# A change to a kernel

A Trainium2 kernel in raw Bass. Each change is traced through the code before it is run; then its result is given, and at the end why.

## The inputs

From the reference program:

~~~python
kernel_name = 'mk_gnn_ffn_d1_gnn_r8_44c1ef'
~~~

The reference program's inputs, by name, type and shape:

~~~text
x: float32 [6250, 256]
src: int32 [100000]
dst: int32 [100000]
edge_attr_64: float32 [100000, 64]
L0_gnn_W: float32 [256, 256]
L0_gnn_A: float32 [1, 576]
L0_ffn_Wr: float32 [256, 8]
L0_ffn_br: float32 [8]
L0_ffn_W1: float32 [8, 256, 256]
L0_ffn_b1: float32 [8, 256]
L0_ffn_g1: float32 [8, 256]
L0_ffn_be1: float32 [8, 256]
L0_ffn_m1: float32 [8, 256]
L0_ffn_v1: float32 [8, 256]
L0_ffn_W2: float32 [8, 256, 256]
L0_ffn_b2: float32 [8, 256]
L0_ffn_g2: float32 [8, 256]
L0_ffn_be2: float32 [8, 256]
L0_ffn_m2: float32 [8, 256]
L0_ffn_v2: float32 [8, 256]
L0_ffn_Wo: float32 [8, 256, 256]
L0_ffn_bo: float32 [8, 256]
~~~

## The kernel

This version passes the check below. Parts that the changes do not touch are left out, as marked.

~~~python
from contextlib import ExitStack
# ... lines 2 to 7 stand in the diff
ALU = mybir.AluOpType
ACT = mybir.ActivationFunctionType
# ... lines 10 to 15 stand in the diff
CAP = TILES * 128
ROW = F + 2
KC = F // 128
SPAN = 32
ROWS_D = EDGES // SPAN
PS = 125
CB = 5
# ... lines 23 to 28 stand in the diff
    1: [("nt0", 0)],
    2: [("scores", 0), ("nt1", 0)],
    3: [("nt2", 0), ("colmax", 0)],
# ... lines 32 to 35 left out
    8: [("aggregate", 0), ("nt2", 1), ("colmax", 1)],
# ... lines 37 to 39 left out
    13: [("aggregate", 1)],
# ... lines 41 to 44 left out
    19: [("turn_x", None)],
# ... lines 46 to 48 left out
    23: [("base", None)],
}
SLOTS = 24
def layer_order():
    out = []
    for n in range(EXPERTS + 2):
        for layer, e in ((1, n), (2, n - 1), (3, n - 2)):
            if 0 <= e < EXPERTS:
                out.append((layer, e))
    return out
LAYERS = layer_order()
def gnn_ffn_program(nc, x, src, dst, edge_attr, gnn_W, gnn_A, Wr, br, W1, b1, g1, be1, m1, v1,
                    W2, b2, g2, be2, m2, v2, Wo, bo, out):
    table = nc.dram_tensor("table", (NODES, ROW), F32, kind="Internal").ap()
    dst_rows = dst.rearrange("(r s) -> r s", s=SPAN)
    x_blocks = x.rearrange("(b p) f -> p b f", p=NB)
    table_blocks = table.rearrange("(b p) f -> p b f", p=NB)
    with ExitStack() as ctx:
        def sb(name, shape, dt=F32):
            return ctx.enter_context(nc.sbuf_tensor(name, shape, dt))
        def sem(name):
            return ctx.enter_context(nc.semaphore(name))
        def pair(name):
# ... lines 72 to 139 stand in the diff
        node6 = sb("node6", [NB, 6], BF16)
        spread = sb("spread", [128, TILES, 2])
        logit = sb("logit", [128, TILES])
        score = sb("score", [128, TILES])
# ... lines 144 to 150 stand in the diff
        lnmv = sb("lnmv", [NB, 2, 2])
# ... lines 152 to 169 stand in the diff
        p_mix = bank("p_mix")
        p_l1 = bank("p_l1")
        p_l2 = bank("p_l2")
        p_l3 = bank("p_l3")
        l_gnn = sem("l_gnn")
        l_dst = sem("l_dst")
# ... lines 176 to 181 stand in the diff
        awide_ready = sem("awide_ready")
        u_done = sem("u_done")
        gw_copied = sem("gw_copied")
        counts_ready = sem("counts_ready")
        counts_summed = sem("counts_summed")
        row_ready = sem("row_ready")
        window_loaded = sem("window_loaded")
# ... lines 189 to 194 left out
        bn_cols_ready = sem("bn_cols_ready")
        stats_ready = sem("stats_ready")
        std_ready = sem("std_ready")
        rstd_ready = sem("rstd_ready")
        table_rows = sem("table_rows")
        table_dots = sem("table_dots")
# ... lines 201 to 207 stand in the diff
        mine_ready = sem("mine_ready")
        colmax_ready = sem("colmax_ready")
        colmax_turned = sem("colmax_turned")
        node_ready = sem("node_ready")
        spread_done = sem("spread_done")
        score_ready = sem("score_ready")
# ... lines 214 to 219 stand in the diff
        projected = sem("projected")
        x1_ready = sem("x1_ready")
        moments_ready = sem("moments_ready")
# ... lines 223 to 228 stand in the diff
        r_exp_ready = sem("r_exp_ready")
        r_w_ready = sem("r_w_ready")
        w_turned = sem("w_turned")
        wT_ready = sem("wT_ready")
# ... lines 233 to 240 stand in the diff
        out_stored = sem("out_stored")
# ... lines 242 to 248 stand in the diff
                        experts(i - 1, *LAYERS[s])
# ... lines 250 to 255 stand in the diff
            group(GROUPS, False, True)
# ... lines 257 to 267 stand in the diff
            sp.dma_start(wr[:], Wr.rearrange("(c p) e -> p c e", p=128)).then_inc(l_small, 16)
            sp.dma_start(br_row[:], br.rearrange("(o e) -> o e", o=1)).then_inc(l_small, 16)
            sp.dma_start(bo_sb[:], bo).then_inc(l_small, 16)
            def store_rows(c, q, last=False):
                sp.wait_ge(table_dots, c + 1)
# ... lines 273 to 279 stand in the diff
                store_rows(CHUNKS - 2 + q, q, last=True)
            sp.wait_ge(starts_ready, 1)
            def load_edges(i, q):
                first = sp.value_load(starts[0:1, bass.ds(i * 2 + q, 1)], min_val=0, max_val=EDGES - CAP)
                for t, of in ((src_t, src), (dst_t, dst)):
# ... lines 285 to 291 stand in the diff
            def next_loads(i):
                for q in range(2):
                    sp.wait_ge(gathered[q], i * (16 * TILES))
# ... lines 295 to 307 stand in the diff
                store_out(i - 2)
            store_out(GROUPS - 2)
            store_out(GROUPS - 1)
            sp.wait_ge(out_stored, 16 * (GROUPS + 1))
        @block.gpsimd
        def _(pool):
            nc.gpsimd.memset(ones[:], 1.0)
            nc.gpsimd.memset(ident[:], 0.0)
# ... lines 316 to 341 stand in the diff
                        bass.IndirectOffsetOnAxis(ap=src_t[:, q, j:j + 1].bitcast(U32), axis=0)).then_inc(gathered[q], 16)
            for q in range(2):
                gather(0, q)
            with pool.Fori(1, GROUPS) as i:
# ... lines 346 to 348 left out
        def _(act):
            act.nop().then_inc(h1_ready, 1)
            act.nop().then_inc(h2_ready, 1)
            act.nop().then_inc(out_stored, 16)
            act.wait_ge(consts_ready, 1)
            act.wait_ge(l_bn, 160)
            for l in range(2):
                last = nc.scalar.activation(bn_tmp[:, l, :], bn_in[:, 5 * l + 4, :], ACT.Sqrt, bias=eps_bn[0:EXPERTS * KC, :])
            last.then_inc(bn_var_ready, 1)
            def table_chunk(c, q):
# ... lines 359 to 361 left out
                wait(act, table_stored[q], (c - q) * 8)
                for b in range(CB):
                    last = nc.scalar.activation(tr[:, q, b, 0:F], xc[:, q, b, :], ACT.Identity,
                                                bias=nmr[:, q, b:b + 1], scale=rstd[:, q, b:b + 1])
# ... lines 366 to 368 left out
            with act.Fori(1, CHUNKS // 2) as i:
                for q in range(2):
                    table_chunk(i * 2 + q, q)
            def attention(i, what, q):
                b = i * 2 + (q or 0)
                if what in ("nt0", "nt1", "nt2"):
                    r = int(what[2])
                    lo, hi = NT_ROUNDS[r]
                    act.wait_ge(nt_done, b * 3 + r + 1)
                    if r == 0:
                        wait(act, spread_done, b)
                    nc.scalar.activation(mine_T[:, lo:hi, :].rearrange("p j e -> p (j e)"),
                                         p_nt[(r) % 2][0:NB, 0:(hi - lo) * 128], ACT.Copy, bias=1.0, scale=-1.0).then_inc(mine_ready, 1)
                elif what == "weights":
# ... lines 383 to 388 stand in the diff
                elif what == "moments":
                    act.wait_ge(moments_ready, i + 1)
# ... lines 391 to 397 stand in the diff
                        last = nc.scalar.activation(r_exp[:, z, :], p_mix[0:NB, z * EXPERTS:(z + 1) * EXPERTS], ACT.Exp,
                                                    bias=r_negmax[:, z:z + 1], accum_out=r_sum[:, z:z + 1])
# ... lines 400 to 419 stand in the diff
        def _(v):
            V = nc.vector
# ... lines 422 to 428 stand in the diff
                    V.bn_stats(st6[:, q, b, :], xc[:, q, b, :])
                v.drain()
                for b in range(CB):
                    last = V.bn_aggr(mv[:, q, b, :], st6[:, q, b, :])
                last.then_inc(stats_ready, 1)
            def scale(c, q):
                v.wait_ge(std_ready, c + 1)
                V.reciprocal(rstd[:, q, :], std[:, q, :])
                v.drain()
                V.scalar_tensor_tensor(out=nmr[:, q, :], in0=mv[:, q, :, 0], scalar=-1.0, in1=rstd[:, q, :],
                                       op0=ALU.mult, op1=ALU.mult).then_inc(rstd_ready, 1)
# ... lines 440 to 448 stand in the diff
                V.tensor_copy(sdst[:, bass.ds(c * CB, CB)], dots[:, q, 1, :])
# ... lines 450 to 464 stand in the diff
            V.tensor_copy(row_i[:], row_f[:]).then_inc(row_ready, 1)
# ... lines 466 to 480 stand in the diff
                V.tensor_tensor(bn_rows[:, 2 * l + 1, :], bn_in[:, 5 * l, :], bn_in[:, 5 * l + 3, :], ALU.subtract)
                v.drain()
                V.tensor_tensor(bn_rows[:, 2 * l + 1, :], bn_rows[:, 2 * l + 1, :], bn_rows[:, 2 * l, :], ALU.mult)
                v.drain()
                last = V.tensor_tensor(bn_rows[:, 2 * l + 1, :], bn_rows[:, 2 * l + 1, :], bn_in[:, 5 * l + 2, :], ALU.add)
            last.then_inc(bn_rows_ready, 1)
            v.wait_ge(start_turned, 1)
            V.tensor_copy(starts[:], p_att[0:1, 64:64 + BLOCKS]).then_inc(starts_ready, 1)
            v.wait_ge(bn_turned, 1)
            V.tensor_copy(bn_cols.rearrange("p n k -> p (n k)"), p_l3[:, 0:4 * EXPERTS * KC]).then_inc(bn_cols_ready, 1)
            dot_rows(0, 0)
            with v.Fori(0, CHUNKS // 2 - 1) as i:
                for q in (1, 0):
                    c = i * 2 + (1 if q else 2)
                    scale(c, q)
                    stats(c + 1, 1 - q)
                    dot_rows(c, q)
            scale(CHUNKS - 1, 1)
# ... lines 499 to 502 left out
            V.tensor_tensor(sdst_r[:], sdst[:], sdst3[:, :, 0], ALU.subtract)
# ... lines 504 to 506 left out
            V.tensor_tensor(sdst_r[:], sdst_r[:], sdst3[:, :, 1], ALU.subtract)
            v.drain()
            V.tensor_copy(sdst3[:, :, 2], sdst_r[:])
# ... lines 510 to 533 stand in the diff
                    V.tensor_copy(node6[:, 0:3], sdst3[:, bass.ds(b, 1), :].rearrange("p o k -> p (o k)"))
                    v.drain()
                    V.tensor_tensor(node_t[:, 1:2], node_t[:, 0:1], sdst[:, bass.ds(b, 1)], ALU.add)
                    v.drain()
                    V.scalar_tensor_tensor(out=node_t[:, 2:3], in0=node_t[:, 1:2], scalar=ALPHA, in1=node_t[:, 1:2],
                                           op0=ALU.mult, op1=ALU.max)
# ... lines 540 to 542 left out
                    V.tensor_tensor(node_t[:, 3:4], node_t[:, 2:3], node6[:, 3:4], ALU.subtract)
# ... lines 544 to 546 left out
                    V.tensor_tensor(node6[:, 5:6], node_t[:, 3:4], node6[:, 4:5], ALU.subtract).then_inc(node_ready, 1)
                elif what == "spread":
                    v.wait_ge(spread_done, b + 1)
                    V.tensor_reduce(spread[:], p_att[:, 128:128 + 6 * TILES].rearrange("p (j v k) -> p j v k", v=2, k=3),
                                    AX.X, ALU.add)
                    v.drain()
                    V.tensor_tensor(logit[:], t_edge[:, q, :], spread[:, :, 0], ALU.add)
                    v.drain()
                    V.scalar_tensor_tensor(out=score[:], in0=logit[:], scalar=ALPHA, in1=logit[:], op0=ALU.mult, op1=ALU.max)
                    v.drain()
                    V.tensor_tensor(logit[:], score[:], spread[:, :, 1], ALU.subtract)
                    v.drain()
                    V.tensor_scalar(score[:], logit[:], 0.0, None, ALU.min).then_inc(score_ready, 1)
# ... lines 560 to 580 stand in the diff
                        V.bn_stats(ln6[:, z, :], x1[:, z, :])
                    v.drain()
                    for z in range(2):
                        last = V.bn_aggr(lnmv[:, z, :], ln6[:, z, :])
                    last.then_inc(moments_ready, 1)
                elif what == "normalise":
                    v.wait_ge(lnstd_ready, i + 1)
                    wait(v, x_turned, i)
                    V.reciprocal(lnr[:], lnstd[:])
                    v.drain()
# ... lines 591 to 596 stand in the diff
                                    negate=True).then_inc(negmax_ready, 1)
                elif what == "gates":
                    v.wait_ge(r_exp_ready, i + 1)
                    V.reciprocal(r_inv[:], r_sum[:])
                    v.drain()
                    for z in range(2):
                        last = V.tensor_scalar(r_w[:, z, :], r_exp[:, z, :], r_inv[:, z:z + 1], None, ALU.mult)
                    last.then_inc(r_w_ready, 1)
# ... lines 605 to 626 stand in the diff
            pe.wait_ge(consts_ready, 1)
            pe.wait_ge(l_gnn, 48)
            for k in range(KC):
                for c in range(KC):
                    o = (k * KC + c) * 128
                    last = T.transpose(p_l1[:, o:o + 128], gw[:, c, k * 128:(k + 1) * 128], ident[:])
            last.then_inc(gwT_done, 1)
            pe.wait_ge(awide_ready, 1)
            for s in range(2):
                for c in range(KC):
                    last = T.matmul(p_l2[:, s * F:(s + 1) * F], a_wide[:, s * KC + c, :], gw[:, c, :],
                                    start=(c == 0), stop=(c == KC - 1))
            last.then_inc(u_done, 1)
            pe.wait_ge(counts_ready, 1)
            T.matmul(p_att[0:BLOCKS, 0:1], below_n[:], ones[0:PS, 0:1], start=True, stop=True).then_inc(counts_summed, 1)
# ... lines 642 to 648 stand in the diff
            pe.wait_ge(gw_copied, 1)
# ... lines 650 to 656 stand in the diff
                    r = int(what[2])
                    lo, hi = NT_ROUNDS[r]
                    if r == 0:
                        pe.wait_ge(other_ready[q], i + 1)
                        wait(pe, mine_ready, b * 3)
# ... lines 662 to 668 stand in the diff
                    wait(pe, score_ready, b)
                    T.transpose(p_att[0:NB, 0:128], colmax[:], ident[:]).then_inc(colmax_turned, 1)
                elif what == "spread":
                    pe.wait_ge(mine_ready, b * 3 + 3)
                    pe.wait_ge(node_ready, b + 1)
                    for j in range(TILES):
                        last = T.matmul(p_att[:, 128 + 6 * j:134 + 6 * j], mine_T[:, j, :], node6[:], start=True, stop=True)
                    last.then_inc(spread_done, 1)
                elif what == "aggregate":
                    pe.wait_ge(wgt_ready, b + 1)
                    wait(pe, agg_ready, b)
                    for j in range(TILES):
                        last = T.matmul(p_agg[0:NB, 0:F + 1], wgt[:, j, :], rows[:, q, j, 0:F + 1], start=(j == 0), stop=(j == TILES - 1))
                    last.then_inc(agg_done, 1)
                elif what == "turn":
                    pe.wait_ge(agg_ready, b + 1)
                    if q == 0:
                        wait(pe, base_ready, i)
# ... lines 687 to 693 stand in the diff
                    for c in range(KC):
                        last = T.matmul(p_mix[0:NB, F:2 * F], aggT[:, c, :], gwT[:, c, :], start=(c == 0), stop=(c == KC - 1))
                    last.then_inc(projected, 1)
                elif what == "turn_x":
                    pe.wait_ge(xn_ready, i + 1)
                    pe.wait_ge(x1_ready, i * 2 + 2)
                    for c in range(KC):
                        for z in range(2):
                            o = (c * 2 + z) * NB
                            last = T.transpose(p_mix[:, o:o + NB], xn[:, z, c * 128:(c + 1) * 128], ident[0:NB, 0:NB])
                    last.then_inc(x_turned, 1)
                elif what == "route":
                    pe.wait_ge(xT_ready, i + 1)
# ... lines 707 to 713 stand in the diff
                    pe.wait_ge(r_w_ready, i + 1)
                    for z in range(2):
                        last = T.transpose(p_mix[0:EXPERTS, z * NB:(z + 1) * NB], r_w[:, z, :], ident[0:NB, 0:NB])
                    last.then_inc(w_turned, 1)
                elif what == "base":
                    pe.wait_ge(wT_ready, i + 1)
                    for z in range(2):
                        last = T.matmul(p_mix[0:NB, z * F:(z + 1) * F], r_wT[:, z * NB:(z + 1) * NB], bo_sb[:], start=True, stop=True)
                    last.then_inc(bias_done, 1)
            def experts(g, layer, e):
                n = g * EXPERTS + e
# ... lines 725 to 751 stand in the diff
        'L0_ffn_g1', 'L0_ffn_be1', 'L0_ffn_m1', 'L0_ffn_v1', 'L0_ffn_W2', 'L0_ffn_b2', 'L0_ffn_g2', 'L0_ffn_be2',
        'L0_ffn_m2', 'L0_ffn_v2', 'L0_ffn_Wo', 'L0_ffn_bo']
def kernel(**inputs):
# ... lines 755 to 763 left out
    out = nc.dram_tensor("out_dram", (NODES, F), F32, kind="ExternalOutput").ap()
# ... lines 765 to 767 left out
~~~

## The check

Each version is built for the chip and then run in the instruction-level simulator with its race detector on. The run must end, and the outputs must be finite and agree with the reference within bounds. A version can fail by a data race, a semaphore race, a deadlock, NaN or inf, wrong values, a read of memory that it has not written, or a refusal by the build. The simulator fills memory that was never written with NaN and refuses most reads of bytes that still belong to an earlier tile.

## Change 1, to the kernel above

~~~diff
--- before.py
+++ after.py
@@ -2,6 +2,7 @@
 import concourse.bass as bass
 from concourse import mybir
 F32 = mybir.dt.float32
+F32R = mybir.dt.float32r
 BF16 = mybir.dt.bfloat16
 I32 = mybir.dt.int32
 U32 = mybir.dt.uint32
@@ -10,6 +11,7 @@
 AX = mybir.AxisListType
 NODES, EDGES, F, EDIM, EXPERTS = 6250, 100000, 256, 64, 8
 NB = 125
+NB_HALF = (NB + 1) // 2
 BLOCKS = NODES // NB
 GROUPS = BLOCKS // 2
 TILES = 17
@@ -23,6 +25,9 @@
 CHUNKS = BLOCKS // CB
 ALPHA, LN_EPS, BN_EPS = 0.2, 1e-5, 1e-3
 FAR = 1e30
+HI, LO = 0, 1
+STAGED = 6
+PRODUCTS = ((HI, HI), (HI, LO), (LO, HI))
 NT_ROUNDS = [(0, 6), (6, 12), (12, 17)]
 STEPS = {
     0: [("edges", 0)],
@@ -72,68 +77,55 @@
             return [sem(f"{name}{q}") for q in range(2)]
         def bank(name, dt=F32):
             return ctx.enter_context(nc.psum_tensor(name, [128, 2048 // (2 if dt == BF16 else 4)], dt))
-        w1 = sb("w1", [128, EXPERTS * KC, F])
-        w2 = sb("w2", [128, EXPERTS * KC, F])
-        wo = sb("wo", [128, EXPERTS * KC, F])
-        gw = sb("gw", [128, KC, F])
+        w1 = sb("w1", [128, 2, EXPERTS * KC, F], F32R)
+        w2 = sb("w2", [128, 2, EXPERTS * KC, F], F32R)
+        wo = sb("wo", [128, 2, EXPERTS * KC, F], F32R)
         gwT = sb("gwT", [128, KC, F])
         a_cols = sb("a_cols", [128, 2 * KC])
-        a_wide = sb("a_wide", [128, 2 * KC, 128])
         a_e = sb("a_e", [128, EDIM])
-        u_rows = sb("u_rows", [128, 2, F])
         wr = sb("wr", [128, KC, EXPERTS])
         br_row = sb("br_row", [1, EXPERTS])
         bo_sb = sb("bo_sb", [EXPERTS, F])
-        bn_in = sb("bn_in", [EXPERTS * KC, 10, 128])
-        bn_tmp = sb("bn_tmp", [EXPERTS * KC, 2, 128])
-        bn_rows = sb("bn_rows", [EXPERTS * KC, 4, 128])
         bn_cols = sb("bn_cols", [128, 4, EXPERTS * KC])
         ident = sb("ident", [128, 128])
         ident_b = sb("ident_b", [128, 128], BF16)
         ones = sb("ones", [128, 128])
         eps_ln = sb("eps_ln", [128, 1])
         eps_bn = sb("eps_bn", [128, 1])
-        dst_all = sb("dst_all", [PS, EDGES // PS], I32)
         bound_row_i = sb("bound_row_i", [128, BLOCKS], I32)
         bound_row = sb("bound_row", [128, BLOCKS])
         bound_col_i = sb("bound_col_i", [BLOCKS, 1], I32)
         bound_col = sb("bound_col", [BLOCKS, 1])
-        below = sb("below", [PS, BLOCKS, EDGES // PS // SPAN])
         below_n = sb("below_n", [PS, BLOCKS])
         row_f = sb("row_f", [BLOCKS, 1])
         row_i = sb("row_i", [BLOCKS, 1], I32)
-        window = sb("window", [BLOCKS, SPAN], I32)
-        in_row = sb("in_row", [BLOCKS, SPAN])
         in_row_n = sb("in_row_n", [BLOCKS, 1])
         start_col = sb("start_col", [BLOCKS, 1])
         starts = sb("starts", [1, BLOCKS], I32)
-        st6 = sb("st6", [NB, 2, CB, 6])
         mv = sb("mv", [NB, 2, CB, 2])
         std = sb("std", [NB, 2, CB])
         rstd = sb("rstd", [NB, 2, CB])
         nmr = sb("nmr", [NB, 2, CB])
         dots = sb("dots", [NB, 2, 2, CB])
-        junk = sb("junk", [NB, 2, F])
         sdst = sb("sdst", [NB, BLOCKS])
         sdst_r = sb("sdst_r", [NB, BLOCKS])
         sdst3 = sb("sdst3", [NB, BLOCKS, 3], BF16)
-        ids_i = sb("ids_i", [128, 2 * NB], I32)
-        ids = sb("ids", [128, 2, NB])
-        two_blocks = sb("two_blocks", [128, NB])
+        node_ids = sb("node_ids", [128, NB, TILES], BF16)
+        block_base = sb("block_base", [128, 2])
+        two_blocks = sb("two_blocks", [128, 1])
+        dst_l = sb("dst_l", [128, TILES], BF16)
         src_t = sb("src_t", [128, 2, TILES], I32)
         dst_t = sb("dst_t", [128, 2, TILES], I32)
         attr = sb("attr", [128, 2, TILES, EDIM])
-        x_in = sb("x_in", [NB, 2, F])
         rows = sb("rows", [128, 2, TILES, ROW])
         early = rows.rearrange("p q j f -> p (q j f)")
         XC, TR = 2 * CB * F, 2 * CB * ROW
         xc = early[0:NB, 0:XC].rearrange("p (q b f) -> p q b f", q=2, b=CB)
         tr = early[0:NB, XC:XC + TR].rearrange("p (q b f) -> p q b f", q=2, b=CB)
-        prod = sb("prod", [128, TILES, EDIM])
         s_edge = sb("s_edge", [128, TILES])
         t_edge = sb("t_edge", [128, 2, TILES])
-        other = sb("other", [128, 2, TILES, NB], BF16)
-        masked = sb("masked", [128, TILES, NB])
+        other = sb("other", [128, 2, NB, TILES], BF16)
+        masked = sb("masked", [128, NB_HALF, TILES])
         colmax = sb("colmax", [128, NB])
         mine_T = sb("mine_T", [NB, TILES, 128], BF16)
         node_t = sb("node_t", [NB, 4])
@@ -144,7 +136,6 @@
         ex = sb("ex", [128, TILES])
         wgt = sb("wgt", [128, TILES, NB])
         den = sb("den", [NB, 2])
-        agg = sb("agg", [NB, F])
         aggT = sb("aggT", [128, KC, NB])
         x1 = sb("x1", [NB, 2, F])
         ln6 = sb("ln6", [NB, 2, 6])
@@ -152,18 +143,38 @@
         lnstd = sb("lnstd", [NB, 2])
         lnr = sb("lnr", [NB, 2])
         xn = sb("xn", [NB, 2, F])
-        xT = sb("xT", [128, KC, 2 * NB])
+        xT = sb("xT", [128, 2, KC, 2 * NB], F32R)
         r_negmax = sb("r_negmax", [NB, 2])
         r_exp = sb("r_exp", [NB, 2, EXPERTS])
         r_sum = sb("r_sum", [NB, 2])
         r_inv = sb("r_inv", [NB, 2])
         r_w = sb("r_w", [NB, 2, EXPERTS])
-        r_wT = sb("r_wT", [EXPERTS, 2 * NB])
+        r_wT = aggT.rearrange("p c n -> p (c n)")[0:EXPERTS, :]
         gate = sb("gate", [NB, 2, EXPERTS])
-        base = sb("base", [NB, 2, F])
-        h1 = sb("h1", [128, 2, KC, 2 * NB])
-        h2 = sb("h2", [128, 2, KC, 2 * NB])
+        agg = base = xn
+        h1 = sb("h1", [128, 2, 2, KC, 2 * NB], F32R)
+        h2 = sb("h2", [128, 2, 2, KC, 2 * NB], F32R)
+        h_mem = sb("h_mem", [128, 2, 512])
+        h_full = h_mem[:, :, 0:KC * 2 * NB].rearrange("p l (c n) -> p l c n", c=KC)
         acc = sb("acc", [NB, 2, F])
+        gw = h_mem[:, 0, :].rearrange("p (c f) -> p c f", c=KC)
+        a_wide = h_mem[:, 1, :].rearrange("p (k n) -> p k n", k=2 * KC)
+        junk = xn
+        w_staged = early[:, XC + TR:XC + TR + STAGED * KC * F].rearrange("p (n c f) -> p n c f", n=STAGED, c=KC)
+        ids_i = early[:, XC + TR:XC + TR + NB * TILES].bitcast(I32)
+        R = EXPERTS * KC
+        wgt_mem = wgt.rearrange("p j n -> p (j n)")
+        bn = wgt_mem[0:R, 0:16 * 128].rearrange("p (k n) -> p k n", n=128)
+        bn_in, bn_tmp, bn_rows = bn[:, 0:10], bn[:, 10:12], bn[:, 12:16]
+        st6 = wgt_mem[0:NB, 16 * 128:16 * 128 + 12 * CB].rearrange("p (q b k) -> p q b k", q=2, k=6)
+        masked_mem = masked.rearrange("p n j -> p (n j)")
+        SAMPLES = EDGES // PS // SPAN
+        HALF = BLOCKS * SAMPLES // 2
+        below = masked_mem[0:PS, 0:HALF].bitcast(BF16).rearrange("p (b n) -> p b n", b=BLOCKS)
+        window = masked_mem[0:BLOCKS, HALF:HALF + SPAN].bitcast(I32)
+        in_row = masked_mem[0:BLOCKS, HALF + SPAN:HALF + 2 * SPAN]
+        dst_all = mine_T.rearrange("p j e -> p (j e)")[0:PS, 0:2 * EDGES // PS].bitcast(I32)
+        u_rows = acc
         p_agg = bank("p_agg")
         p_nt = [bank("p_nt0", BF16), bank("p_nt1", BF16)]
         p_att = bank("p_att")
@@ -176,6 +187,8 @@
         l_bn = sem("l_bn")
         l_small = sem("l_small")
         l_w = sem("l_w")
+        w_hi_ready = sem("w_hi_ready")
+        w_split = sem("w_split")
         l_x = pair("l_x")
         consts_ready = sem("consts_ready")
         gwT_done = sem("gwT_done")
@@ -201,7 +214,7 @@
         table_stored = pair("table_stored")
         edges_loaded = pair("edges_loaded")
         x_loaded = pair("x_loaded")
-        ids_ready = pair("ids_ready")
+        products_ready = pair("products_ready")
         gathered = pair("gathered")
         other_ready = pair("other_ready")
         nt_done = sem("nt_done")
@@ -214,6 +227,7 @@
         exp_ready = sem("exp_ready")
         wgt_ready = sem("wgt_ready")
         agg_done = sem("agg_done")
+        den_ready = sem("den_ready")
         agg_ready = sem("agg_ready")
         agg_turned = sem("agg_turned")
         aggT_ready = sem("aggT_ready")
@@ -223,6 +237,7 @@
         lnstd_ready = sem("lnstd_ready")
         xn_ready = sem("xn_ready")
         x_turned = sem("x_turned")
+        xT_hi_ready = sem("xT_hi_ready")
         xT_ready = sem("xT_ready")
         routed = sem("routed")
         negmax_ready = sem("negmax_ready")
@@ -233,8 +248,12 @@
         bias_done = sem("bias_done")
         base_ready = sem("base_ready")
         l1_done = sem("l1_done")
+        h1_full = sem("h1_full")
+        h1_hi_ready = sem("h1_hi_ready")
         h1_ready = sem("h1_ready")
         l2_done = sem("l2_done")
+        h2_full = sem("h2_full")
+        h2_hi_ready = sem("h2_hi_ready")
         h2_ready = sem("h2_ready")
         l3_done = sem("l3_done")
         y_added = sem("y_added")
@@ -242,7 +261,7 @@
         def wait(eng, semaphore, value):
             if not isinstance(value, int) or value > 0:
                 eng.wait_ge(semaphore, value)
-        def over_groups(eng, attention, experts, slots=True):
+        def over_groups(eng, attention, experts, last_expert=None):
             def group(i, attend, expert):
                 for s in range(SLOTS):
                     if expert:
@@ -250,6 +269,8 @@
                     if attend:
                         for what, q in STEPS.get(s, []):
                             attention(i, what, q)
+                if expert and last_expert:
+                    last_expert(i - 1)
             group(0, True, False)
             with eng.Fori(1, GROUPS) as i:
                 group(i, True, True)
@@ -257,11 +278,11 @@
         block = ctx.enter_context(nc.Block())
         @block.sync
         def _(sp):
-            sp.dma_start(gw[:], gnn_W.rearrange("(c p) f -> p c f", p=128)).then_inc(l_gnn, 16)
+            sp.dma_start(gw, gnn_W.rearrange("(c p) f -> p c f", p=128)).then_inc(l_gnn, 16)
             sp.dma_start(a_cols[:], gnn_A[0, 0:2 * F].rearrange("(c p) -> p c", p=128), allow_slow_non_contiguous=True).then_inc(l_gnn, 16)
             sp.dma_start(a_e[:], gnn_A[0:1, 2 * F:2 * F + EDIM].broadcast_to([128, EDIM])).then_inc(l_gnn, 16)
             sp.dma_start(xc[:, 0], x_blocks[:, 0:CB, :]).then_inc(l_x[0], 16)
-            sp.dma_start(dst_all[:], dst.rearrange("(p n) -> p n", p=PS)).then_inc(l_dst, 16)
+            sp.dma_start(dst_all, dst.rearrange("(p n) -> p n", p=PS)).then_inc(l_dst, 16)
             sp.dma_start(xc[:, 1], x_blocks[:, CB:2 * CB, :]).then_inc(l_x[1], 16)
             for n, a in enumerate((b1, g1, be1, m1, v1, b2, g2, be2, m2, v2)):
                 sp.dma_start(bn_in[:, n, :], a.rearrange("e (c p) -> (e c) p", p=128)).then_inc(l_bn, 16)
@@ -273,7 +294,12 @@
                 sp.dma_start(table_blocks[:, bass.ds(c * CB, CB), :], tr[:, q]).then_inc(table_stored[q], 16)
                 if not last:
                     sp.dma_start(xc[:, q], x_blocks[:, bass.ds(c * CB + 2 * CB, CB), :]).then_inc(l_x[q], 16)
+            sp.wait_ge(consts_ready, 1)
             with sp.Fori(0, CHUNKS // 2 - 1) as i:
+                sp.wait_ge(w_split, i * STAGED)
+                for n in range(STAGED):
+                    w, k = (W1, W2, Wo)[n % 3], n // 3
+                    sp.dma_start(w_staged[:, n], w[bass.ds(i * 2 + k, 1)].rearrange("e (c p) f -> p (e c) f", p=128)).then_inc(l_w, 16)
                 for q in range(2):
                     store_rows(i * 2 + q, q)
             for q in range(2):
@@ -285,7 +311,7 @@
                     sp.dma_start(t[:, q, :], of[bass.ds(first, CAP)].rearrange("(p j) -> p j", j=TILES)).then_inc(edges_loaded[q], 16)
                 sp.dma_start(attr[:, q], edge_attr[bass.ds(first, CAP), :].rearrange("(p j) d -> p j d", j=TILES)).then_inc(edges_loaded[q], 16)
             def load_x(i, q):
-                sp.dma_start(x_in[:, q, :], x[bass.ds(i * (2 * NB) + q * NB, NB), :]).then_inc(x_loaded[q], 16)
+                sp.dma_start(x1[:, q, :], x[bass.ds(i * (2 * NB) + q * NB, NB), :]).then_inc(x_loaded[q], 16)
             def store_out(g):
                 sp.wait_ge(y_added, g * EXPERTS + EXPERTS + 1)
                 sp.dma_start(out[bass.ds(g * (2 * NB), 2 * NB), :].rearrange("(q p) f -> p q f", p=NB), acc[:]).then_inc(out_stored, 16)
@@ -295,13 +321,12 @@
                     sp.wait_ge(other_ready[q], i)
                     load_edges(i, q)
                 for q in range(2):
-                    sp.wait_ge(x1_ready, i * 2 - 1 + q)
+                    if q == 0:
+                        sp.wait_ge(base_ready, i)
                     load_x(i, q)
             for q in range(2):
                 load_edges(0, q)
                 load_x(0, q)
-            for t, w in ((w1, W1), (w2, W2), (wo, Wo)):
-                sp.dma_start(t[:], w.rearrange("e (c p) f -> p (e c) f", p=128)).then_inc(l_w, 16)
             next_loads(1)
             with sp.Fori(2, GROUPS) as i:
                 next_loads(i)
@@ -316,26 +341,40 @@
             nc.gpsimd.memset(eps_ln[:], LN_EPS)
             nc.gpsimd.memset(eps_bn[:], BN_EPS)
             nc.gpsimd.memset(two_blocks[:], float(2 * NB))
+            for q in range(2):
+                nc.gpsimd.memset(block_base[:, q:q + 1], float(NB * q - 2 * NB))
             nc.gpsimd.iota(bound_row_i[:], pattern=[[NB, BLOCKS]], base=0, channel_multiplier=0)
             nc.gpsimd.iota(bound_col_i[:], pattern=[[0, 1]], base=0, channel_multiplier=NB)
-            nc.gpsimd.iota(ids_i[:], pattern=[[1, 2 * NB]], base=0, channel_multiplier=0)
+            nc.gpsimd.iota(ids_i, pattern=[[1, NB], [0, TILES]], base=0, channel_multiplier=0)
             pool.drain()
             nc.gpsimd.affine_select(out=ident[:], in_=ident[:], compare_op=ALU.not_equal, fill=1.0, base=0,
                                     pattern=[[-1, 128]], channel_multiplier=1)
             nc.gpsimd.tensor_copy(bound_row[:], bound_row_i[:])
             nc.gpsimd.tensor_copy(bound_col[:], bound_col_i[:])
-            nc.gpsimd.tensor_scalar(ids.rearrange("p q n -> p (q n)"), ids_i[:], float(-2 * NB), None, ALU.add)
+            nc.gpsimd.tensor_copy(node_ids.rearrange("p n j -> p (n j)"), ids_i)
             pool.drain()
             nc.gpsimd.tensor_copy(ident_b[:], ident[:]).then_inc(consts_ready, 1)
+            def split_weights(i):
+                for n in range(STAGED):
+                    pool.wait_ge(l_w, i * (16 * STAGED) + 16 * STAGED)
+                    w, k = (w1, w2, wo)[n % 3], n // 3
+                    e = bass.ds(i * (2 * KC) + k * KC, KC)
+                    nc.gpsimd.tensor_copy(w[:, HI, e], w_staged[:, n]).then_inc(w_hi_ready, 1)
+                    pool.wait_ge(w_hi_ready, i * STAGED + n + 1)
+                    nc.gpsimd.tensor_tensor(w[:, LO, e], w_staged[:, n], w[:, HI, e].bitcast(F32), ALU.subtract).then_inc(w_split, 1)
             pool.wait_ge(row_ready, 1)
-            nc.gpsimd.indirect_dma_start(window[:], None, dst_rows, bass.IndirectOffsetOnAxis(ap=row_i[:].bitcast(U32), axis=0)).then_inc(window_loaded, 16)
+            nc.gpsimd.indirect_dma_start(window, None, dst_rows, bass.IndirectOffsetOnAxis(ap=row_i[:].bitcast(U32), axis=0)).then_inc(window_loaded, 16)
+            with pool.Fori(0, EXPERTS // 2) as i:
+                split_weights(i)
             for q in range(2):
                 pool.wait_ge(table_stored[q], 16 * (CHUNKS // 2))
             def gather(i, q):
                 wait(pool, other_ready[q], i)
+                pool.wait_ge(edges_loaded[q], i * 48 + 48)
+                nc.gpsimd.tensor_tensor(block_base[:, q:q + 1], block_base[:, q:q + 1], two_blocks[:], ALU.add)
                 wait(pool, agg_done, i * 2 + q - 1)
-                pool.wait_ge(edges_loaded[q], i * 48 + 48)
-                nc.gpsimd.tensor_tensor(ids[:, q, :], ids[:, q, :], two_blocks[:], ALU.add).then_inc(ids_ready[q], 1)
+                nc.gpsimd.tensor_tensor(attr[:, q], attr[:, q], a_e[:].unsqueeze(1).broadcast_to([128, TILES, EDIM]),
+                                        ALU.mult).then_inc(products_ready[q], 1)
                 for j in range(TILES):
                     nc.gpsimd.indirect_dma_start(
                         rows[:, q, j, :], None, table,
@@ -383,6 +422,10 @@
                     act.wait_ge(score_ready, b + 1)
                     wait(act, wgt_ready, b)
                     nc.scalar.activation(ex[:], score[:], ACT.Exp).then_inc(exp_ready, 1)
+                elif what == "aggregate":
+                    act.wait_ge(den_ready, b + 1)
+                    wait(act, agg_turned, b)
+                    nc.scalar.activation(agg[:, q, :], p_agg[0:NB, 0:F], ACT.Copy, scale=den[:, 1:2]).then_inc(agg_ready, 1)
                 elif what == "turn":
                     act.wait_ge(agg_turned, b + 1)
                     nc.scalar.activation(aggT.rearrange("p c n -> p (c n)"), p_mix[:, 0:KC * NB], ACT.Copy).then_inc(aggT_ready, 1)
@@ -391,7 +434,7 @@
                     nc.scalar.activation(lnstd[:], lnmv[:, :, 1], ACT.Sqrt, bias=eps_ln[0:NB, :]).then_inc(lnstd_ready, 1)
                 elif what == "turn_x":
                     act.wait_ge(x_turned, i + 1)
-                    nc.scalar.activation(xT.rearrange("p c n -> p (c n)"), p_mix[:, 0:KC * 2 * NB], ACT.Copy).then_inc(xT_ready, 1)
+                    nc.scalar.activation(xT[:, HI].rearrange("p c n -> p (c n)"), p_mix[:, 0:KC * 2 * NB], ACT.Copy).then_inc(xT_hi_ready, 1)
                 elif what == "route":
                     act.wait_ge(negmax_ready, i + 1)
                     for z in range(2):
@@ -400,20 +443,22 @@
                     last.then_inc(r_exp_ready, 1)
                 elif what == "turn_w":
                     act.wait_ge(w_turned, i + 1)
-                    nc.scalar.activation(r_wT[:], p_mix[0:EXPERTS, 0:2 * NB], ACT.Copy).then_inc(wT_ready, 1)
+                    nc.scalar.activation(r_wT, p_mix[0:EXPERTS, 0:2 * NB], ACT.Copy).then_inc(wT_ready, 1)
             def experts(g, layer, e):
                 n = g * EXPERTS + e
                 if layer == 3:
                     return
-                done, bank_, h, ready = ((l1_done, p_l1, h1, h1_ready), (l2_done, p_l2, h2, h2_ready))[layer - 1]
+                done, bank_, h, full, hi_ready, lo_ready = ((l1_done, p_l1, h1, h1_full, h1_hi_ready, h1_ready),
+                                                            (l2_done, p_l2, h2, h2_full, h2_hi_ready, h2_ready))[layer - 1]
+                act.wait_ge(lo_ready, n + 1)
                 act.wait_ge(done, n + 1)
-                if False:
-                    act.wait_ge(bn_cols_ready, 1)
                 for m in range(KC):
                     k = e * KC + m
-                    last = nc.scalar.activation(h[:, e % 2, m, :], bank_[:, m * 2 * NB:(m + 1) * 2 * NB], ACT.Relu,
+                    last = nc.scalar.activation(h_full[:, layer - 1, m, :], bank_[:, m * 2 * NB:(m + 1) * 2 * NB], ACT.Relu,
                                                 bias=bn_cols[:, 2 * layer - 1, k:k + 1], scale=bn_cols[:, 2 * layer - 2, k:k + 1])
-                last.then_inc(ready, 1)
+                last.then_inc(full, 1)
+                act.wait_ge(full, n + 1)
+                nc.scalar.activation(h[:, e % 2, HI], h_full[:, layer - 1], ACT.Copy).then_inc(hi_ready, 1)
             act.wait_ge(bn_cols_ready, 1)
             over_groups(act, attention, experts)
         @block.vector
@@ -422,7 +467,7 @@
             v.nop().then_inc(y_added, 1)
             V.memset(tr[:, :, :, F:F + 1], 1.0)
             v.wait_ge(l_gnn, 48)
-            V.tensor_copy(a_wide[:], a_cols[:].unsqueeze(2).broadcast_to([128, 2 * KC, 128])).then_inc(awide_ready, 1)
+            V.tensor_copy(a_wide, a_cols[:].unsqueeze(2).broadcast_to([128, 2 * KC, 128])).then_inc(awide_ready, 1)
             def stats(c, q):
                 v.wait_ge(l_x[q], (c - q) * 8 + 16)
                 for b in range(CB):
@@ -440,9 +485,9 @@
             def dot_rows(c, q):
                 v.wait_ge(table_rows, c + 1)
                 for b in range(CB):
-                    V.tensor_tensor_reduce(junk[:, 0, :], tr[:, q, b, 0:F], u_rows[0:NB, 0, :], 1.0, 0.0, ALU.mult, ALU.add,
+                    V.tensor_tensor_reduce(junk[:, 0, :], tr[:, q, b, 0:F], u_rows[:, 0, :], 1.0, 0.0, ALU.mult, ALU.add,
                                            dots[:, q, 0, b:b + 1])
-                    V.tensor_tensor_reduce(junk[:, 1, :], tr[:, q, b, 0:F], u_rows[0:NB, 1, :], 1.0, 0.0, ALU.mult, ALU.add,
+                    V.tensor_tensor_reduce(junk[:, 1, :], tr[:, q, b, 0:F], u_rows[:, 1, :], 1.0, 0.0, ALU.mult, ALU.add,
                                            dots[:, q, 1, b:b + 1])
                     v.drain()
                 V.tensor_copy(tr[:, q, :, F + 1], dots[:, q, 0, :]).then_inc(table_dots, 1)
@@ -450,15 +495,14 @@
             stats(0, 0)
             v.wait_ge(l_dst, 16)
             v.wait_ge(consts_ready, 1)
-            n_s = EDGES // PS // SPAN
-            V.tensor_tensor(below[:], dst_all.rearrange("p (n s) -> p n s", s=SPAN)[:, :, 0].unsqueeze(1).broadcast_to([PS, BLOCKS, n_s]),
-                            bound_row[0:PS, :].unsqueeze(2).broadcast_to([PS, BLOCKS, n_s]), ALU.is_lt)
-            v.drain()
-            V.tensor_reduce(below_n[:], below[:], AX.X, ALU.add).then_inc(counts_ready, 1)
+            V.tensor_tensor(below, dst_all.rearrange("p (n s) -> p n s", s=SPAN)[:, :, 0].unsqueeze(1).broadcast_to([PS, BLOCKS, SAMPLES]),
+                            bound_row[0:PS, :].unsqueeze(2).broadcast_to([PS, BLOCKS, SAMPLES]), ALU.is_lt)
+            v.drain()
+            V.tensor_reduce(below_n[:], below, AX.X, ALU.add).then_inc(counts_ready, 1)
             v.wait_ge(gwT_done, 1)
             V.tensor_copy(gwT.rearrange("p c f -> p (c f)"), p_l1[:, :]).then_inc(gw_copied, 1)
             v.wait_ge(u_done, 1)
-            V.tensor_copy(u_rows.rearrange("p s f -> p (s f)"), p_l2[:, :])
+            V.tensor_copy(u_rows.rearrange("p s f -> p (s f)"), p_l2[0:NB, :])
             v.wait_ge(counts_summed, 1)
             V.tensor_scalar(row_f[:], p_att[0:BLOCKS, 0:1], -1.0, 0.0, ALU.add, ALU.max)
             v.drain()
@@ -466,15 +510,15 @@
             scale(0, 0)
             stats(1, 1)
             v.wait_ge(window_loaded, 16)
-            V.tensor_scalar(in_row[:], window[:], bound_col[:, 0:1], None, ALU.is_lt)
-            v.drain()
-            V.tensor_reduce(in_row_n[:], in_row[:], AX.X, ALU.add)
+            V.tensor_scalar(in_row, window, bound_col[:, 0:1], None, ALU.is_lt)
+            v.drain()
+            V.tensor_reduce(in_row_n[:], in_row, AX.X, ALU.add)
             v.drain()
             V.scalar_tensor_tensor(out=start_col[:], in0=row_f[:], scalar=float(SPAN), in1=in_row_n[:], op0=ALU.mult, op1=ALU.add)
             v.drain()
             V.tensor_scalar(start_col[:], start_col[:], float(EDGES - CAP), None, ALU.min).then_inc(start_ready, 1)
             v.wait_ge(bn_var_ready, 1)
-            V.reciprocal(bn_tmp[:], bn_tmp[:])
+            V.reciprocal(bn_tmp, bn_tmp)
             v.drain()
             for l in range(2):
                 V.tensor_tensor(bn_rows[:, 2 * l, :], bn_in[:, 5 * l + 1, :], bn_tmp[:, l, :], ALU.mult)
@@ -510,24 +554,26 @@
             def attention(i, what, q):
                 b = i * 2 + (q or 0)
                 if what == "edges":
-                    v.drain()
-                    v.wait_ge(edges_loaded[q], i * 48 + 48)
-                    V.tensor_tensor(prod[:], attr[:, q], a_e[:].unsqueeze(1).broadcast_to([128, TILES, EDIM]), ALU.mult)
-                    v.drain()
-                    V.tensor_reduce(s_edge[:], prod[:], AX.X, ALU.add)
-                    v.wait_ge(ids_ready[q], i + 1)
+                    v.wait_ge(products_ready[q], i + 1)
+                    V.tensor_scalar(dst_l[:], dst_t[:, q, :], block_base[:, q:q + 1], None, ALU.subtract)
+                    V.tensor_reduce(s_edge[:], attr[:, q], AX.X, ALU.add)
+                    v.drain()
                     wait(v, nt_done, (b - 1) * 3)
-                    V.tensor_tensor(other[:, q], dst_t[:, q, :].unsqueeze(2).broadcast_to([128, TILES, NB]),
-                                    ids[:, q, :].unsqueeze(1).broadcast_to([128, TILES, NB]), ALU.not_equal).then_inc(other_ready[q], 1)
+                    V.tensor_tensor(other[:, q], dst_l[:].unsqueeze(1).broadcast_to([128, NB, TILES]), node_ids[:],
+                                    ALU.not_equal).then_inc(other_ready[q], 1)
                 elif what == "scores":
-                    v.drain()
+                    v.wait_ge(other_ready[q], i + 1)
                     v.wait_ge(gathered[q], i * (16 * TILES) + 16 * TILES)
                     V.tensor_tensor(t_edge[:, q, :], rows[:, q, :, F + 1], s_edge[:], ALU.add)
                     v.drain()
-                    V.scalar_tensor_tensor(out=masked[:], in0=other[:, q], scalar=-FAR,
-                                           in1=t_edge[:, q, :].unsqueeze(2).broadcast_to([128, TILES, NB]), op0=ALU.mult, op1=ALU.add)
-                    v.drain()
-                    V.tensor_reduce(colmax[:], masked.rearrange("p j n -> p n j"), AX.X, ALU.max).then_inc(colmax_ready, 1)
+                    for lo, hi in ((0, NB_HALF), (NB_HALF, NB)):
+                        V.scalar_tensor_tensor(out=masked[:, 0:hi - lo], in0=other[:, q, lo:hi], scalar=-FAR,
+                                               in1=t_edge[:, q, :].unsqueeze(1).broadcast_to([128, hi - lo, TILES]), op0=ALU.mult, op1=ALU.add)
+                        v.drain()
+                        last = V.tensor_reduce(colmax[:, lo:hi], masked[:, 0:hi - lo], AX.X, ALU.max)
+                        if lo == 0:
+                            v.drain()
+                    last.then_inc(colmax_ready, 1)
                 elif what == "nodemax":
                     v.wait_ge(colmax_turned, b + 1)
                     V.tensor_reduce(node_t[:, 0:1], p_att[0:NB, 0:128], AX.X, ALU.max)
@@ -560,21 +606,18 @@
                 elif what == "weights":
                     v.wait_ge(exp_ready, b + 1)
                     wait(v, agg_done, b)
-                    V.scalar_tensor_tensor(out=wgt[:], in0=other[:, q], scalar=0.0,
+                    V.scalar_tensor_tensor(out=wgt[:], in0=other[:, q].rearrange("p n j -> p j n"), scalar=0.0,
                                            in1=ex[:].unsqueeze(2).broadcast_to([128, TILES, NB]),
                                            op0=ALU.is_equal, op1=ALU.mult).then_inc(wgt_ready, 1)
                 elif what == "aggregate":
                     v.wait_ge(agg_done, b + 1)
-                    wait(v, agg_turned, b)
                     V.tensor_scalar(den[:, 0:1], p_agg[0:NB, F:F + 1], 1e-30, None, ALU.max)
                     v.drain()
-                    V.reciprocal(den[:, 1:2], den[:, 0:1])
-                    v.drain()
-                    V.tensor_scalar(agg[:], p_agg[0:NB, 0:F], den[:, 1:2], None, ALU.mult).then_inc(agg_ready, 1)
+                    V.reciprocal(den[:, 1:2], den[:, 0:1]).then_inc(den_ready, 1)
                 elif what == "project":
                     v.wait_ge(projected, b + 1)
                     v.wait_ge(x_loaded[q], i * 16 + 16)
-                    V.tensor_tensor(x1[:, q, :], p_mix[0:NB, F:2 * F], x_in[:, q, :], ALU.add).then_inc(x1_ready, 1)
+                    V.tensor_tensor(x1[:, q, :], p_mix[0:NB, F:2 * F], x1[:, q, :], ALU.add).then_inc(x1_ready, 1)
                 elif what == "moments":
                     v.drain()
                     for z in range(2):
@@ -591,6 +634,10 @@
                     for z in range(2):
                         last = V.tensor_scalar(xn[:, z, :], x1[:, z, :], lnmv[:, z, 0:1], lnr[:, z:z + 1], ALU.subtract, ALU.mult)
                     last.then_inc(xn_ready, 1)
+                elif what == "turn_x":
+                    v.wait_ge(xT_hi_ready, i + 1)
+                    V.tensor_tensor(xT[:, LO].rearrange("p c n -> p (c n)"), p_mix[:, 0:KC * 2 * NB],
+                                    xT[:, HI].rearrange("p c n -> p (c n)").bitcast(F32), ALU.subtract).then_inc(xT_ready, 1)
                 elif what == "route":
                     v.wait_ge(routed, i + 1)
                     V.tensor_reduce(r_negmax[:], p_mix[0:NB, 0:2 * EXPERTS].rearrange("p (q e) -> p q e", q=2), AX.X, ALU.max,
@@ -605,22 +652,29 @@
                 elif what == "base":
                     v.wait_ge(bias_done, i + 1)
                     V.tensor_tensor(base[:], p_mix[0:NB, :].rearrange("p (q f) -> p q f", q=2), x1[:], ALU.add).then_inc(base_ready, 1)
-            def experts(g, layer, e):
-                if layer != 3:
+            def add_layer(g, layer, e):
+                n = g * EXPERTS + e
+                if layer < 3:
+                    h, hi_ready, ready = ((h1, h1_hi_ready, h1_ready), (h2, h2_hi_ready, h2_ready))[layer - 1]
+                    v.wait_ge(hi_ready, n + 1)
+                    V.tensor_tensor(h[:, e % 2, LO], h_full[:, layer - 1], h[:, e % 2, HI].bitcast(F32), ALU.subtract).then_inc(ready, 1)
                     return
-                n = g * EXPERTS + e
                 if e == 0:
-                    v.drain()
                     V.tensor_copy(gate[:], r_w[:])
-                v.drain()
-                if e == 0:
+                    v.drain()
                     v.wait_ge(out_stored, g * 16 + 16)
                 v.wait_ge(l3_done, n + 1)
                 for z in range(2):
                     last = V.scalar_tensor_tensor(out=acc[:, z, :], in0=p_l3[0:NB, z * F:(z + 1) * F], scalar=gate[:, z, e:e + 1],
                                                   in1=(base if e == 0 else acc)[:, z, :], op0=ALU.mult, op1=ALU.add)
                 last.then_inc(y_added, 1)
-            over_groups(v, attention, experts)
+            def experts(g, layer, e):
+                s = LAYERS.index((layer, e))
+                if s > 0:
+                    add_layer(g, *LAYERS[s - 1])
+            def last_expert(g):
+                add_layer(g, *LAYERS[-1])
+            over_groups(v, attention, experts, last_expert)
         @block.tensor
         def _(pe):
             T = nc.tensor
@@ -642,7 +696,6 @@
             pe.wait_ge(start_ready, 1)
             T.matmul(p_att[0:1, 64:64 + BLOCKS], start_col[:], ident[0:BLOCKS, 0:BLOCKS], start=True, stop=True).then_inc(start_turned, 1)
             pe.wait_ge(bn_rows_ready, 1)
-            R = EXPERTS * KC
             for n in range(4):
                 last = T.transpose(p_l3[:, n * R:(n + 1) * R], bn_rows[:, n, :], ident[0:R, 0:R])
             last.then_inc(bn_turned, 1)
@@ -650,7 +703,6 @@
             pe.wait_ge(starts_ready, 1)
             pe.wait_ge(bn_cols_ready, 1)
             pe.wait_ge(l_small, 48)
-            pe.wait_ge(l_w, 48)
             def attention(i, what, q):
                 b = i * 2 + (q or 0)
                 if what in ("nt0", "nt1", "nt2"):
@@ -662,7 +714,7 @@
                     if r == 2:
                         pe.wait_ge(mine_ready, b * 3 + 1)
                     for j in range(lo, hi):
-                        last = T.transpose(p_nt[r % 2][0:NB, (j - lo) * 128:(j - lo + 1) * 128], other[:, q, j, :], ident_b[:])
+                        last = T.transpose(p_nt[r % 2][0:NB, (j - lo) * 128:(j - lo + 1) * 128], other[:, q, :, j], ident_b[:])
                     last.then_inc(nt_done, 1)
                 elif what == "colmax":
                     pe.wait_ge(colmax_ready, b + 1)
@@ -687,7 +739,7 @@
                     else:
                         pe.wait_ge(x1_ready, b)
                     for c in range(KC):
-                        last = T.transpose(p_mix[:, c * NB:(c + 1) * NB], agg[:, c * 128:(c + 1) * 128], ident[0:NB, 0:NB])
+                        last = T.transpose(p_mix[:, c * NB:(c + 1) * NB], agg[:, q, c * 128:(c + 1) * 128], ident[0:NB, 0:NB])
                     last.then_inc(agg_turned, 1)
                 elif what == "project":
                     pe.wait_ge(aggT_ready, b + 1)
@@ -707,7 +759,9 @@
                     for z in range(2):
                         o = p_mix[0:NB, z * EXPERTS:(z + 1) * EXPERTS]
                         for c in range(KC):
-                            T.matmul(o, xT[:, c, z * NB:(z + 1) * NB], wr[:, c, :], start=(c == 0), stop=False)
+                            for part in (HI, LO):
+                                T.matmul(o, xT[:, part, c, z * NB:(z + 1) * NB].bitcast(F32), wr[:, c, :],
+                                         start=(c == 0 and part == HI), stop=False)
                         last = T.matmul(o, ones[0:1, 0:NB], br_row[:], start=False, stop=True)
                     last.then_inc(routed, 1)
                 elif what == "turn_w":
@@ -725,27 +779,31 @@
                 if layer == 1:
                     if e == 0:
                         pe.wait_ge(xT_ready, g + 1)
+                        pe.wait_ge(w_split, 3 * EXPERTS)
                     pe.wait_ge(h1_ready, n + 1)
                     for m in range(KC):
                         for c in range(KC):
-                            last = T.matmul(p_l1[:, m * 2 * NB:(m + 1) * 2 * NB], w1[:, e * KC + c, m * 128:(m + 1) * 128], xT[:, c, :],
-                                            start=(c == 0), stop=(c == KC - 1))
+                            for a, b in PRODUCTS:
+                                last = T.matmul(p_l1[:, m * 2 * NB:(m + 1) * 2 * NB], w1[:, a, e * KC + c, m * 128:(m + 1) * 128], xT[:, b, c, :],
+                                                start=(c == 0 and (a, b) == PRODUCTS[0]), stop=(c == KC - 1 and (a, b) == PRODUCTS[-1]))
                     last.then_inc(l1_done, 1)
                 elif layer == 2:
                     pe.wait_ge(h2_ready, n + 1)
                     pe.wait_ge(h1_ready, n + 2)
                     for m in range(KC):
                         for c in range(KC):
-                            last = T.matmul(p_l2[:, m * 2 * NB:(m + 1) * 2 * NB], w2[:, e * KC + c, m * 128:(m + 1) * 128], h1[:, e % 2, c, :],
-                                            start=(c == 0), stop=(c == KC - 1))
+                            for a, b in PRODUCTS:
+                                last = T.matmul(p_l2[:, m * 2 * NB:(m + 1) * 2 * NB], w2[:, a, e * KC + c, m * 128:(m + 1) * 128], h1[:, e % 2, b, c, :],
+                                                start=(c == 0 and (a, b) == PRODUCTS[0]), stop=(c == KC - 1 and (a, b) == PRODUCTS[-1]))
                     last.then_inc(l2_done, 1)
                 else:
                     pe.wait_ge(y_added, n + 1)
                     pe.wait_ge(h2_ready, n + 2)
                     for z in range(2):
                         for c in range(KC):
-                            last = T.matmul(p_l3[0:NB, z * F:(z + 1) * F], h2[:, e % 2, c, z * NB:(z + 1) * NB], wo[:, e * KC + c, :],
-                                            start=(c == 0), stop=(c == KC - 1))
+                            for a, b in PRODUCTS:
+                                last = T.matmul(p_l3[0:NB, z * F:(z + 1) * F], h2[:, e % 2, a, c, z * NB:(z + 1) * NB], wo[:, b, e * KC + c, :],
+                                                start=(c == 0 and (a, b) == PRODUCTS[0]), stop=(c == KC - 1 and (a, b) == PRODUCTS[-1]))
                     last.then_inc(l3_done, 1)
             over_groups(pe, attention, experts)
 _INS = ['x', 'src', 'dst', 'edge_attr_64', 'L0_gnn_W', 'L0_gnn_A', 'L0_ffn_Wr', 'L0_ffn_br', 'L0_ffn_W1', 'L0_ffn_b1',
~~~

### Trace

1. Hunks in order.
   - Constants: F32R, `NB_HALF`=63, HI/LO, `STAGED`=6.
   - Buffers: w1/w2/wo/xT/h1/h2 get HI and LO halves. Many buffers become views: gw and a_wide in h_mem, bn_* and st6 in wgt, below/window/in_row in masked, dst_all in mine_T, u_rows=acc, junk=agg=base=xn, r_wT in aggT, w_staged and ids_i in rows.
   - Semaphores: w_hi_ready, w_split, products_ready, den_ready, xT_hi_ready, h*_full, h*_hi_ready.
   - `over_groups` gains last_expert.
   - sync: staged weight loads; x loads into x1.
   - gpsimd: node_ids, split_weights, attr product.
   - scalar: agg, HI copies. vector: LO subtractions one slot late, node-major masks. tensor: three products per step.

2. Space, in bytes per partition.
   - w1+w2+wo = 98304; rows 35088; attr 8704; other 8500; wgt 8500; h1+h2 16000; mine_T 4352; masked 4284; node_ids 4250; h_mem 4096; xT 4000. That is 196078.
   - acc, x1, xn, gwT 8192; aggT 1000; bo_sb 1024; ident, ident_b, ones 1280; bn_cols 256; a_e, a_cols, wr, br_row 368; bound_row_i, bound_row, below_n, starts 800; mv to dots 280; sdst, sdst_r, sdst3 700. Running 209978.
   - src_t, dst_t 272; s_edge, t_edge, dst_l 238; colmax 500; spread, logit, score, ex 340; tiny ones about 370. About 211.7 thousand of about 212.8 thousand. Some 1.1 thousand bytes remain, and 32-byte rounding of the buffers costs slightly less. Tight, but it fits by this count.

3. View extents.
   - rows has 8772 words; XC+TR=2560+2580=5140, staged weights end at 8212, ids_i at 7265.
   - wgt has 2125 words: bn 2048, st6 ends at 2108. masked has 1071: below 625, in_row ends at 689. mine_T has 2176 bf16, dst_all takes 1600.
   - ids_i sits under w_staged; sync's `sp.wait_ge(consts_ready, 1)` comes after the node_ids copy and `pool.drain()`.

4. Does a later user overwrite a view early?
   - gw and a_wide die at u_done; scalar writes h_full after bn_cols_ready, which follows u_done on the vector engine.
   - bn_rows die at bn_turned; wgt is written by vector after that wait. u_rows=acc is rewritten only by vector.
   - mine_T and masked are written only after the start-up counts.

5. Weight split. CHUNKS=10, so sync runs i=0..3 and loads 24 pieces; gpsimd runs i=0..3. Piece n goes to expert 2i+n//3, rows `i * (2 * KC) + k * KC`. Trip 0 waits l_w≥96, trip 3 waits 384: full totals. Sync's `w_split, i * STAGED` (0, 6, 12, 18) protects the reload. Tensor waits `w_split, 3 * EXPERTS`=24. The LO read of HI follows a w_hi_ready wait.

6. What orders the last staged read with the gathers? Trip 3, n=5 reads words 7700..8212 of rows. gather(0,1) writes rows[:,1] from 4386 on, so j=12..14 overlap. No wait of gpsimd names w_split=24; waits on table_stored and edges_loaded do not imply it. Between the two stand in the same gpsimd queue two block_base adds, two attr products and 17 gathers. The Trainium skill's GPSIMD page says the SWDGE descriptors are built by Q7 cores; it also says consecutive Pool instructions are not a barrier between cores, so a lagging core could in principle still read. Each core finishes its share of the split before those two products, and the final stores and edge loads follow the weight load by several DMA latencies. A residual doubt stays open here.

7. Edges. block_base starts at 125q-250, gather(0,q) makes it 125q, gather(i,q) 250i+125q. dst minus that is exact in bf16 for 0..124; far values round but stay outside that range. products_ready sits on the operation after the add. Vector's reads of attr and dst_t finish before other_ready, which sync awaits before reloading. a_e is covered through row_ready, since vector passed `l_gnn, 48` first.

8. Scores. The removed drain is replaced by `v.wait_ge(other_ready[q], i + 1)`. Halves are 63 and 62 nodes, with a drain before masked is reused. The transposes read `other[:, q, :, j]`, matching the new layout.

9. xn as agg, xn, base. base(i-1) is read in add_layer(3,0), index 5, run by vector in slot 6. agg for q=0 is written in slot 8 after den_ready, which vector raises after that read. Normalise follows x1_ready, which needs projected, after both turns. base follows bias_done, after turn_x has read xn. p_agg: scalar reads after den_ready; the next aggregate waits agg_ready.

10. x1 loads. Load(i) waits `base_ready, i`, the last reader in group i-1. Could the store deadlock? add_layer(g,3,0) needs store g-1, issued after next_loads(g+1), which needs base_ready g+1; that occurs before iteration g+1. It closes.

11. r_wT over aggT: w_turned comes after both projects on the tensor engine, and the next turn waits base_ready.

12. Experts. Scalar for n waits lo_ready n+1; the opening nop supplies 1. h_full gets h*_full, then HI, then vector writes LO and raises ready to n+2. Slot e%2 was last read by the next layer's expert n-2, issued before this layer's n on a TensorE whose matmuls complete in program order.
   - Slot ends: slot 21 (2,7), 22 (3,6), 23 (3,7). Tensor in slot 23 needs y_added of (3,6), added by vector at the start of slot 23, before it awaits bias_done. last_expert adds (3,7). No cycle.
   - The removed drain between acc updates: tensor layer 3 waits `y_added, n + 1`, and vector waits l3_done, so the previous update has finished. gate keeps its drain.

13. xT: overwritten in slot 19 after x_turned, behind L1 expert 7 in slot 18. Vector reads p_mix after xT_hi_ready, so the two readers do not collide; tensor rewrites it after xT_ready.

14. Legality and accuracy. gpsimd touches SBUF only; LO of xT has one PSUM input. F32R operands are written as F32R; the bitcast reads are plain fp32. Hi·hi+hi·lo+lo·hi with `start` on the first product only gives near-fp32 sums. The activation Copy with a pointer scale is within what ACTIVATE takes.

15. Weighing. Aliases, counts and slot order close. The riskiest access is gather(0,1) over the staged weights, held only by gpsimd queue order behind `split_weights`; an unordered pair there would be a data race. Next is the tight space. The forecast is a pass, with the data race as the main alternative.

Verdict before the run: it passes the check (chance of passing: 66 in 100).

### Result

The version failed with a data race.

~~~text
RaceCondition: Single-core race (core 0)
WRITE(rows) without proper synchronization with prior op READ(rows) which is Pool instruction #69, but this WRITE is only synchronized with Pool instructions through #68. The current op is SDMA packets on SWDGE queue 0 (qPoolDynamic) engines 0,1,2,3,4,5,6,7,8,9,10,11,12,13,14,15 (#30 on engine 0).
Prior Instruction I-426 :  PL TensorTensor out=[dt.float32r@wo_set:R[Pool_tmp_427][[8192, 128], [1, 512]]] in=[dt.float32@rows_set+7700:[[8772, 128], [1, 512]], dt.float32@wo_set:R[Pool_tmp_421][[8192, 128], [1, 512]]] op=AluOpType.subtract  update:S[w_split]++1
Current Instruction I-528 :  PL DMACopy out=[dt.float32@rows_set+7482:[[8772, 128], [1, 258]]] in=[dt.float32@table_set:[[258, 6250], [1, 258]], dt.uint32@src_t_set+29:[[34, 128], [1, 1]], R[Pool_last_index_526]] queue=qPoolDynamic mode=Copy oob_is_err=True cce_op=AluOpType.bypass single_packet=False ant_dge_precooked=False  update:S[gathered1]+=16
~~~

## Trying a fix

Step 6 names it: the final split of piece 5 is Pool #69, reading `rows` from 7700; the gather of q=1, j=12 writes 7482 to 7739 and is ordered only through #68. Gpsimd must await all 24 `w_split` increments before `gather`.

~~~diff
--- before.py
+++ after.py
@@ -367,4 +367,5 @@
             with pool.Fori(0, EXPERTS // 2) as i:
                 split_weights(i)
+            pool.wait_ge(w_split, 3 * EXPERTS)
             for q in range(2):
                 pool.wait_ge(table_stored[q], 16 * (CHUNKS // 2))
~~~

Four trips of six subtractions raise `w_split` to 24, so the wait covers every staged read before any gather into `rows`. The sync engine feeds the splits without needing a gather first, so no deadlock arises, and no space is added. The run stopped at the start-up gathers, so the aliases, the late low-part subtractions and the numerical bounds in the group loop remain untested; these carry most of the doubt. Chance of passing: 80 in 100.

The patched version passed the check.

The run confirms that the missing wait was the only fault this check reports; the patched version was not run on a chip. The patch cures the fault. The wait stands ahead of both gathers, so it also holds the gather of q=0, which ends at word 4386, short of the staged weights at 5140, and the first products on `attr`. That start-up overlap with the last split is given up; every line of the change stays.

## Why change 1 failed

The deciding rule comes from the message: a DMA write must be synchronized with the earlier Pool read of the same bytes, and a place later in the same queue does not supply that. The waits that gpsimd makes on `edges_loaded` and `table_stored` come from sync, whose highest `w_split` wait is 18, and the `agg_done` wait is skipped at 0. Before the change the weights went by DMA straight into `w1`, `w2` and `wo`, so no Pool instruction read staged weights in `rows`.

On a chip, the Trainium skill's GPSIMD page says consecutive Pool instructions are no barrier between cores, so a lagging core could still be reading. Four Pool compute instructions and 29 gathers lie between, so whether harm occurs is unclear (not run).

The trace in hindsight. Step 6 found the exact hazard and saw that "No wait of gpsimd names w_split=24". It then left it as "A residual doubt stays open here", and step 15 forecast a pass although the pair was "held only by gpsimd queue order".

Two comforts were unproved. That each core finishes its split share before the products orders nothing across cores, and a DMA is not tied to each core's share. That stores and edge loads "follow the weight load" gives no order against the subtraction that reads it: sync's highest `w_split` wait is 18, so nothing orders them after that subtraction. The "17 gathers" reach only to the start of gather(0,1): the 12 gathers of q=1 with j=0..11 also precede the reported one, 29 in all.

The printed code showed the answer: in the failing version the final `.then_inc(w_split, 1)` is awaited at 24 only by `pe.wait_ge(w_split, 3 * EXPERTS)`, and `gather(0, 0)` and `gather(0, 1)` wait for nothing that tensor does after that wait (through `starts_ready` and `table_dots` they depend only on its start-up work). An unordered overlapping pair such as this read and write is what the race detector reports, with no regard to distance. The patched version adds that one wait to gpsimd and passes.

To carry over. When a staging buffer is aliased onto a DMA destination, find a completion wait, direct or through other engines' waits, or, where the reading engine also issues the DMA, an explicit drain of it, that covers the very last staged read before the first overlapping DMA. For a compute read, issue from the same Pool queue, at any distance, does not replace it.
